# A change to a kernel

A Trainium2 kernel in raw Bass. Each change is traced through the code before it is run; then its result is given, and at the end why.

## The inputs

From the reference program:

~~~python
kernel_name = 'mk_decoder_postln_d1_seqx_r8_c48b53'
~~~

The reference program's inputs, by name, type and shape:

~~~text
x: float32 [64, 64, 256]
ctx_2048: float32 [64, 64, 256]
itok_BxS_0_1023: int32 [64, 64]
L0_attn_Wq: float32 [256, 2048]
L0_attn_Wk: float32 [256, 2048]
L0_attn_Wv: float32 [256, 2048]
L0_attn_Wproj: float32 [2048, 256]
L0_attn_q_rms_w: float32 [128]
L0_attn_k_rms_w: float32 [128]
L0_attn_subln_w: float32 [128]
L0_xattn_W_kvc: float32 [256, 64]
L0_xattn_W_dq: float32 [256, 96]
L0_xattn_W_uq: float32 [96, 2048]
L0_xattn_W_qr: float32 [96, 1024]
L0_xattn_W_uk: float32 [64, 2048]
L0_xattn_W_kr: float32 [64, 64]
L0_xattn_W_uv: float32 [64, 2048]
L0_xattn_W_o: float32 [2048, 256]
L0_ffn_w_gate: float32 [1024, 256]
L0_ffn_w_up: float32 [1024, 256]
L0_ffn_w_down: float32 [256, 1024]
~~~

## The kernel

This version passes the check below. Parts that the changes do not touch are left out, as marked.

~~~python
import concourse.bass as bass
from concourse import mybir
from concourse.alu_op_type import AluOpType as ALU
from contextlib import ExitStack
F32 = mybir.dt.float32
BF16 = mybir.dt.bfloat16
I32 = mybir.dt.int32
ACT = mybir.ActivationFunctionType
AX = mybir.AxisListType.X
P = 128
B, T, C = 64, 64, 256
TOK = B * T
H, D = 16, 128
CC = C // P
TILE = 512
NT = TOK // TILE
PB = TILE // P
NB = TOK // P
BT = TILE // T
KVC, QC, R = 64, 96, 64
HP = H // 2
DFF = 1024
FC = DFF // P
EPS = 1e-5
SCALE = (D + R) ** -0.5
# ... lines 26 to 31 stand in the diff
    if not isinstance(count, int) or count > 0:
        eng.wait_ge(sem, count)
def high(tile, rows, lo, hi):
    return tile[rows, lo:hi].bitcast(BF16)[:, 1::2]
def slots(eng, slot, heads, inner=NT, lags=4):
    last = heads * inner
    for j in range(inner):
        slot(0, j, j, lambda lag: lag <= j)
    with eng.Fori(1, heads) as h:
        for j in range(inner):
            slot(h, j, h * inner + j, lambda lag: True)
    for j in range(lags - 1):
        slot(heads, j, last + j, lambda lag: lag > j)
def at(tile, i):
    return tile[:, i] if isinstance(i, int) else tile[:, bass.ds(i, 1)].squeeze(1)
def build(nc, a, out):
    ctx = ExitStack()
    with ctx:
        def sem(name):
            return ctx.enter_context(nc.semaphore(name))
        def sb(name, shape, dt, where=ctx):
            return where.enter_context(nc.sbuf_tensor(name, shape, dt))
# ... lines 54 to 137 stand in the diff
    ntop, total = sb("ntop", [P, PB], F32), sb("total", [P, PB], F32)
    mean_sq, r = sb("mean_sq", [P, 2 * PB], F32), sb("r", [P, 2 * PB], F32)
    def ps(name, n=TILE):
# ... lines 141 to 146 stand in the diff
    s_qsql, s_ksql, s_ysql = sem("a_qsql"), sem("a_ksql"), sem("a_ysql")
# ... lines 148 to 162 stand in the diff
                for b in range(PB):
# ... lines 164 to 176 stand in the diff
                    row_square_sums(PB, y_sq, y_sql).then_inc(s_yss, 1)
                if has(1):
                    wait(pe, s_qe, n)
                    wait(pe, s_kn, n)
                    wait(pe, s_ve, n)
                    for b in range(PB):
                        blk = slice(b * P, (b + 1) * P)
                        last = nc.tensor.matmul(svP[:, blk], q[:, (j - 1) % 2, blk], kn[:, blk], start=True, stop=True)
                    last.then_inc(s_s, 1)
                if has(2):
                    wait(pe, s_exp, n - 1)
                    wait(pe, s_ye, n - 2)
                    for b in range(PB):
                        last = nc.tensor.transpose(pyP[:, b * P:(b + 1) * P], probs[:, b, :], ident[:, :])
                    last.then_inc(s_pt, 1)
# ... lines 192 to 202 stand in the diff
                    wait(pe, s_qsql, n + 1)
                    wait(pe, s_mean, n)
                    row_square_sums(0, q_sq, q_sql).then_inc(s_qss, 1)
                    wait(pe, s_ksql, n + 1)
                    nc.tensor.matmul(kssP[:, :], ones[:, :], high(k_sq, slice(None), 0, TILE), start=True, stop=False)
# ... lines 208 to 216 stand in the diff
                    wait(pe, s_bias, n)
                    for b in range(PB):
# ... lines 219 to 232 stand in the diff
                    nc.scalar.activation(q_sq[:, :], qP[:, :], ACT.Square).then_inc(s_qsq, 1)
                    wait(act, s_s, n - 1)
                    nc.scalar.activation(q[:, j % 2, :], qP[:, :], ACT.Copy).then_inc(s_qe, 1)
                    wait(act, s_k, n + 1)
                    wait(act, s_kss, n)
                    nc.scalar.activation(k_sq[:, :], kP[:, :], ACT.Square).then_inc(s_ksq, 1)
                if has(1) or has(3):
                    cols = slice(0 if has(1) else PB, 2 * PB if has(3) else PB)
                    wait(act, s_mean, n)
                    if has(2):
                        wait(act, s_bias, n - 1)
                    wait(act, s_acc, n - 3)
                    nc.scalar.activation(r[:, cols], mean_sq[:, cols], ACT.Ln).then_inc(s_rln, 1)
                    wait(act, s_rln, n)
                    nc.scalar.activation(r[:, cols], r[:, cols], ACT.Exp, scale=-0.5).then_inc(s_r, 1)
                if has(2):
# ... lines 249 to 254 stand in the diff
                    wait(act, s_eps, n - 1)
                    for b in range(PB):
                        last = nc.scalar.activation(probs[:, b, :], scores[:, b, :], ACT.Exp, bias=ntop[:, b:b + 1], accum_out=total[:, b:b + 1])
                    last.then_inc(s_exp, 1)
                if has(0):
                    wait(act, s_kss, n + 1)
                    wait(act, s_kn, n)
                    nc.scalar.activation(rk[:, :], kssP[:, :], ACT.Ln, bias=eps_col[:, :], scale=1.0 / D).then_inc(s_kln, 1)
                    wait(act, s_kln, n + 1)
                    nc.scalar.activation(rk[:, :], rk[:, :], ACT.Exp, scale=-0.5).then_inc(s_rk, 1)
                if has(2):
                    wait(act, s_y, n - 1)
                    wait(act, s_yss, n - 2)
                    nc.scalar.activation(y_sq[:, :], pyP[:, :], ACT.Square).then_inc(s_ysq, 1)
# ... lines 269 to 281 stand in the diff
                        wait(dve, s_qss, n)
                    if has(3):
                        wait(dve, s_yss, n - 2)
                        wait(dve, s_eps, n - 2)
                    wait(dve, s_rln, n - 1)
# ... lines 287 to 293 stand in the diff
                    for b in range(PB):
                        last = nc.vector.scalar_tensor_tensor(scores[:, b, :], svP[:, b * P:(b + 1) * P], r[:, b:b + 1], row, ALU.mult, ALU.add)
# ... lines 296 to 303 stand in the diff
                    for b in range(PB):
                        acc = X[:, jj * PB + b, :]
                        last = nc.vector.scalar_tensor_tensor(acc, projP[:, b * C:(b + 1) * C], r[:, PB + b:PB + b + 1], acc, ALU.mult, ALU.add)
                    last.then_inc(s_acc, 1)
                if has(1):
                    wait(dve, s_exp, n)
                    wait(dve, s_mean, n)
                    nc.vector.scalar_tensor_tensor(eps_qy[:, (j - 1) % 2, PB:2 * PB], total[:, :], EPS, total[:, :], ALU.mult, ALU.mult).then_inc(s_eps, 1)
                if has(0):
# ... lines 313 to 324 stand in the diff
                    low_part(y_sql, y_sq).then_inc(s_ysql, 1)
                    wait(pool, s_ye, n - 2)
                    wait(pool, s_proj, n - 3)
                    low_part(yl, y).then_inc(s_yl, 1)
                if has(0):
                    wait(pool, s_qsq, n + 1)
                    wait(pool, s_qss, n)
                    low_part(q_sql, q_sq).then_inc(s_qsql, 1)
# ... lines 333 to 339 stand in the diff
    gap, rstd, shift = sb(tag + "_gap", [P, NB], F32), sb(tag + "_rstd", [P, NB], F32), sb(tag + "_shift", [P, NB], F32)
    s_stats, s_small, s_ln, s_rstd, s_shift = (sem(f"{tag}_{n}") for n in ("stats", "small", "ln", "rstd", "shift"))
    s_dve, s_act, s_out = sem(tag + "_dve"), sem(tag + "_act"), sem(tag + "_out")
    own = PB // 2
    with nc.Block() as block:
        @block.vector
        def _(dve):
            with dve.Fori(0, NT) as j:
                for b in range(PB):
                    nc.vector.bn_stats(at(stats, j * PB + b), at(X, j * PB + b)).then_inc(s_stats, 1)
            dve.wait_ge(s_stats, NB)
            nc.vector.tensor_tensor(mean[:, :], stats[:, :, 1], stats[:, :, 4], ALU.add).then_inc(s_small, 1)
            nc.vector.tensor_tensor(gap[:, :], stats[:, :, 1], stats[:, :, 4], ALU.subtract).then_inc(s_small, 1)
            nc.vector.tensor_tensor(var[:, :], stats[:, :, 2], stats[:, :, 5], ALU.add).then_inc(s_small, 1)
            dve.wait_ge(s_small, 3)
            nc.vector.tensor_scalar(mean[:, :], mean[:, :], 0.5, None, ALU.mult).then_inc(s_small, 1)
            nc.vector.scalar_tensor_tensor(gap[:, :], gap[:, :], 0.25, gap[:, :], ALU.mult, ALU.mult).then_inc(s_small, 1)
            dve.wait_ge(s_small, 5)
            nc.vector.scalar_tensor_tensor(var[:, :], var[:, :], 1.0 / C, gap[:, :], ALU.mult, ALU.add).then_inc(s_small, 1)
            dve.wait_ge(s_rstd, 1)
            nc.vector.scalar_tensor_tensor(shift[:, :], mean[:, :], -1.0, rstd[:, :], ALU.mult, ALU.mult).then_inc(s_shift, 1)
# ... lines 361 to 367 left out
        def _(act):
            nc.scalar.preload_act_table_set(EXP_LN)
            act.wait_ge(s_small, 6)
            nc.scalar.activation(rstd[:, :], var[:, :], ACT.Ln, bias=eps_col[:, :]).then_inc(s_ln, 1)
            act.wait_ge(s_ln, 1)
            nc.scalar.activation(rstd[:, :], rstd[:, :], ACT.Exp, scale=-0.5).then_inc(s_rstd, 1)
            act.wait_ge(s_shift, 1)
            with act.Fori(0, NT) as j:
                for b in range(own, PB):
                    x = at(X, j * PB + b)
                    last = nc.scalar.activation(x, x, ACT.Identity, bias=shift[:, bass.ds(j * PB + b, 1)],
                                                scale=rstd[:, bass.ds(j * PB + b, 1)])
                last.then_inc(s_act, 1)
        if out is not None:
            @block.sync
            def _(sp):
                dst = out.rearrange("(n p) c -> p n c", p=P)
                with sp.Fori(0, NT) as j:
                    sp.wait_ge(s_dve, j + 1)
# ... lines 387 to 401 stand in the diff
        def ps(name, n=TILE):
# ... lines 403 to 422 stand in the diff
            qrs_v = qrs[:, :].rearrange("p (g k) -> p g k", g=HP)
            splits = [(dqf[:, :, :], lambda k: dq[:, k]), (kvf[:, :, :], lambda k: kvw[:, k]),
                      (qr_v, lambda k: WQ[0:QC, k, :, 1, :]),
                      (qrs_v, lambda k: WQ[0:QC, k, :, 2, :]),
# ... lines 427 to 448 stand in the diff
                    nc.gpsimd.memset(qc[:, :, :], 0.0)
# ... lines 450 to 456 stand in the diff
                    for h in range(H):
                        o = KVC * (h % 2)
                        last = nc.tensor.matmul(BP_[o:o + KVC, (h // 2) * C:(h // 2 + 1) * C], uvT[:, h, :], wo[:, h, :], start=True, stop=True)
# ... lines 460 to 466 stand in the diff
                            act.wait_ge(s_A, 1)
                        if src is foldB:
                            act.wait_ge(s_B, 1)
# ... lines 470 to 484 stand in the diff
        kvP, krP, ksP, tkP, qcP = ps("kvP"), ps("krP"), ps("ksP"), ps("tkP"), ps("qcP")
        xtP = ps("xtP", CC * TILE)
        n_ = ("chi", "clo", "kv", "kf", "kr", "krr", "kss", "kf2", "khi", "klo", "tk", "tke", "xt", "xhi", "xlo", "qc", "qhi", "qlo", "krs")
        t_ = {n: sem("xp_" + n) for n in n_}
        with nc.Block() as block:
            @block.sync
            def _(sp):
                src = a["ctxT"].rearrange("(c p) t -> p c t", p=P)
                for j in range(NT):
                    if j:
                        sp.wait_ge(t_["clo"], j)
                    sp.dma_start(ctxf[:, :, :], src[:, :, j * TILE:(j + 1) * TILE]).then_inc(s_ctx, 16)
            @block.tensor
            def _(pe):
                for j in range(NT):
# ... lines 500 to 534 left out
                    nc.tensor.matmul(ksP[R:P, :], wkr[:, R:2 * R], kf[0:KVC, :], start=True, stop=True).then_inc(t_["kr"], 1)
            @block.scalar
            def _(act):
                for j in range(NT):
                    tok = slice(j * TILE, (j + 1) * TILE)
                    act.wait_ge(s_ctx, 16 * (j + 1))
                    if j:
                        act.wait_ge(t_["tk"], j)
                    nc.scalar.activation(ctxT[:, 0], ctxf[:, :, :], ACT.Copy).then_inc(t_["chi"], 1)
# ... lines 544 to 546 left out
                    nc.scalar.activation(x1T[:, 0], xtP[:, :].rearrange("p (c t) -> p c t", c=CC), ACT.Copy).then_inc(t_["xhi"], 1)
# ... lines 548 to 550 left out
                    nc.scalar.activation(kf[0:KVC, :], kvP[0:KVC, :], ACT.Copy).then_inc(t_["kf"], 1)
# ... lines 552 to 554 left out
                    nc.scalar.activation(KV[T:P, j * PB:(j + 1) * PB, KVC:P], tk[T:P], ACT.Copy).then_inc(t_["tke"], 1)
                    act.wait_ge(t_["qc"], j + 1)
                    nc.scalar.activation(qc[0:QC, 0, tok], qcP[0:QC, :], ACT.Copy).then_inc(t_["qhi"], 1)
                    act.wait_ge(t_["kf2"], j + 1)
                    nc.scalar.activation(kh[:, 0, tok], kf[:, :], ACT.Copy).then_inc(t_["khi"], 1)
            @block.vector
            def _(dve):
                def over_batches(k):
                    return tabs[R:P, k, :].unsqueeze(1).to_broadcast([R, BT, T])
                for j in range(NT):
                    tok = slice(j * TILE, (j + 1) * TILE)
                    dve.wait_ge(t_["chi"], j + 1)
                    nc.vector.tensor_tensor(ctxT[:, 1], ctxf[:, :, :], ctxT[:, 0], ALU.subtract).then_inc(t_["clo"], 1)
                    dve.wait_ge(t_["xhi"], j + 1)
                    nc.vector.tensor_tensor(x1T[:, 1], xtP[:, :].rearrange("p (c t) -> p c t", c=CC), x1T[:, 0], ALU.subtract).then_inc(t_["xlo"], 1)
                    dve.wait_ge(t_["qhi"], j + 1)
                    nc.vector.tensor_tensor(qc[0:QC, 1, tok], qcP[0:QC, :], qc[0:QC, 0, tok], ALU.subtract).then_inc(t_["qlo"], 1)
# ... lines 572 to 585 left out
    probsT = sb("x_probsT", [P, TILE], F32)
# ... lines 587 to 589 left out
    def ps(name, n=TILE):
        return part.enter_context(nc.psum_tensor(name, [P, n], F32))
    qP = [ps("xq0"), ps("xq1"), ps("xq2")]
    sP, ptP, oP = ps("xsP"), ps("xptP"), ps("xoP")
    projP = ps("xprojP", PB * C)
    s_q, s_s, s_pt, s_o, s_proj = (sem("c_" + n) for n in ("q", "s", "pt", "o", "proj"))
    s_lat, s_rot, s_qh, s_ql, s_bias, s_top, s_exp, s_inv, s_norm = (sem("c_" + n) for n in ("lat", "rot", "qh", "ql", "bias", "top", "exp", "inv", "norm"))
    s_pte, s_oe, s_ol, s_acc = (sem("c_" + n) for n in ("pte", "oe", "ol", "acc"))
    with nc.Block() as block:
        @block.tensor
        def _(pe):
            def slot(g, j, n, has):
# ... lines 602 to 644 left out
        def _(act):
            def slot(g, j, n, has):
                if has(5):
                    wait(act, s_o, n - 4)
                    wait(act, s_proj, n - 5)
                    src = oP[:, :].rearrange("p (b i t) -> p b i t", b=PB, i=2)
                    dst = oT[:, :].rearrange("p (b q t) -> p b q t", b=PB, q=2)
# ... lines 652 to 677 left out
        def _(dve):
            def slot(g, j, n, has):
# ... lines 680 to 710 left out
        def _(pool):
            def slot(g, j, n, has):
                if has(3):
                    wait(pool, s_inv, n - 2)
                    p_ = probs[:, (j - 3) % 2]
                    nc.gpsimd.tensor_tensor(p_, p_, inv[:, :].unsqueeze(2).to_broadcast([P, BT, T]), ALU.mult).then_inc(s_norm, 1)
                if has(5):
                    wait(pool, s_oe, n - 4)
                    wait(pool, s_proj, n - 5)
                    nc.gpsimd.tensor_tensor(oTl[:, :], oT[:, :], high(oT, slice(None), 0, TILE), ALU.subtract).then_inc(s_ol, 1)
                if has(1):
                    s = (j - 1) % 2
                    wait(pool, s_lat, n)
                    wait(pool, s_qh, n)
                    wait(pool, s_s, n - 2)
                    flat = qh[:, s].rearrange("p b i t -> p (b i t)")
                    nc.gpsimd.tensor_tensor(qhl[:, s, :], flat, flat.bitcast(BF16)[:, 1::2], ALU.subtract).then_inc(s_ql, 1)
            slots(pool, slot, HP, lags=7)
def feed_forward(nc, a, X, ident, sem, sb, part):
# ... lines 730 to 736 left out
    with ExitStack() as own:
        def tmp(name, shape, dt=F32):
            return own.enter_context(nc.sbuf_tensor(name, shape, dt))
        wf = [tmp("wgf", [P, CC, DFF]), tmp("wuf", [P, CC, DFF]), tmp("wdf", [P, FC, C])]
        wq = [wg, wu, wd]
        ones = tmp("onesf", [P, P])
# ... lines 743 to 745 left out
        sumP = own.enter_context(nc.psum_tensor("wsumP", [P, TILE], F32))
        tP = [own.enter_context(nc.psum_tensor(f"xqP{i}", [P, CC * TILE], BF16)) for i in range(2)]
        s_ld, s_d, s_ones, s_sum, s_sumP, s_t, s_te, s_xq, s_id = (sem("fp_" + n) for n in ("ld", "dve", "ones", "sum", "sumP", "t", "te", "xq", "id"))
        with nc.Block() as block:
            @block.sync
            def _(sp):
                sp.dma_start(wf[0][:, :, :], a["wgT"].rearrange("(c p) n -> p c n", p=P)).then_inc(s_ld, 16)
                sp.dma_start(wf[1][:, :, :], a["wuT"].rearrange("(c p) n -> p c n", p=P)).then_inc(s_ld, 16)
                sp.dma_start(wf[2][:, :, :], a["wdT"].rearrange("(c p) n -> p c n", p=P)).then_inc(s_ld, 16)
            @block.vector
            def _(dve):
# ... lines 757 to 784 left out
            def _(pe):
                pe.wait_ge(s_xq, 1)
                pe.wait_ge(s_id, 1)
                for j in range(NT):
                    if j >= 2:
                        pe.wait_ge(s_te, j - 1)
                    for c in range(CC):
                        for b in range(PB):
                            last = nc.tensor.transpose(tP[j % 2][:, c * TILE + b * P:c * TILE + (b + 1) * P],
                                                       xq[:, j * PB + b, c * P:(c + 1) * P], identb[:, :])
                    last.then_inc(s_t, 1)
                pe.wait_ge(s_sum, 3)
                pe.wait_ge(s_ones, 1)
                nc.tensor.matmul(sumP[:, 0:3], ones[:, :], sums[:, :], start=True, stop=True).then_inc(s_sumP, 1)
            @block.scalar
            def _(act):
                for j in range(NT):
                    act.wait_ge(s_t, j + 1)
                    nc.scalar.activation(xqT[:, :, j * TILE:(j + 1) * TILE], tP[j % 2][:, :].rearrange("p (c t) -> p c t", c=CC), ACT.Copy).then_inc(s_te, 1)
# ... lines 804 to 812 left out
    s_sig, s_h, s_max, s_sc, s_inv, s_dsc, s_hm, s_te, s_y = (sem("f_" + n) for n in ("sig", "h", "max", "sc", "inv", "dsc", "hm", "te", "y"))
    def column(tile, n):
        return tile[:, n:n + 1] if isinstance(n, int) else tile[:, bass.ds(n, 1)]
    with nc.Block() as block:
        @block.tensor
        def _(pe):
            def slot(g, j, n, has):
# ... lines 820 to 834 left out
                if has(3):
                    wait(pe, s_te, n - 2)
                    wait(pe, s_y, n - 3)
# ... lines 838 to 842 left out
        def _(act):
            def slot(g, j, n, has):
                if has(0):
                    wait(act, s_g, n + 1)
                    wait(act, s_h, n - 1)
                    nc.scalar.activation(sig[:, j % 2, :], gP[:, :], ACT.Sigmoid, scale=column(gsc, n)).then_inc(s_sig, 1)
                if has(1):
                    s, jj = (j - 1) % 2, (j - 1) % UN
                    wait(act, s_inv, n)
                    wait(act, s_t, n - 2)
                    nc.scalar.activation(hm[:, s, :], hs[:, s, :], ACT.Identity, bias=magic[:, :], scale=hinv[:, jj:jj + 1]).then_inc(s_hm, 1)
                if has(2):
                    wait(act, s_t, n - 1)
                    wait(act, s_dn, n - 3)
                    nc.scalar.activation(hqT[:, j % 2, :], tP[:, :], ACT.Copy, bias=-MAGIC).then_inc(s_te, 1)
            slots(act, slot, NB // UN, UN)
        @block.vector
        def _(dve):
            def slot(g, j, n, has):
                if has(0):
# ... lines 863 to 865 left out
                    nc.vector.scalar_tensor_tensor(hs[:, j % 2, :], uP[:, :], column(usc, n), sig[:, j % 2, :],
                                                   ALU.mult, ALU.mult).then_inc(s_h, 1)
# ... lines 868 to 870 left out
                    nc.vector.tensor_scalar(hsc[:, j:j + 1], hsc[:, j:j + 1], EPS, 1.0 / 127.0, ALU.max, ALU.mult).then_inc(s_sc, 1)
                    wait(dve, s_sc, n + 1)
                    nc.vector.reciprocal(hinv[:, j:j + 1], hsc[:, j:j + 1]).then_inc(s_inv, 1)
                    nc.vector.tensor_scalar(dsc[:, j:j + 1], hsc[:, j:j + 1], wsc[:, 2:3], None, ALU.mult).then_inc(s_dsc, 1)
                if has(3):
# ... lines 876 to 879 left out
                    nc.vector.scalar_tensor_tensor(x, dP[:, 0:C], dsc[:, jj:jj + 1], x, ALU.mult, ALU.add).then_inc(s_y, 1)
            slots(dve, slot, NB // UN, UN)
def constants():
# ... lines 883 to 887 left out
    bias = np.where(dist >= 0, -dist[:, None, :].transpose(1, 0, 2) * slopes[:, None, None], NEG)
    bias = np.where(same, bias, NEG).transpose(1, 0, 2).reshape(P, H * P)
    half = R // 2
# ... lines 891 to 893 left out
    rope = np.tile(np.concatenate([cos * SCALE, sin * SCALE, cos, sin], axis=1), (2, 1))
    keys = np.tile(np.arange(T) + LOOKBACK / 2, (P, 1))
    return {"ident": np.eye(P, dtype=np.float32), "bias": bias.astype(np.float32),
            "rope": rope.astype(np.float32), "keys": keys.astype(np.float32)}
def kernel(**inputs):
    import numpy as np
    import concourse.bacc as bacc
    from concourse.bass_utils import run_bass_kernel_spmd
    nc = bacc.Bacc("TRN2", target_bir_lowering=False, num_devices=1)
    x = np.asarray(inputs["x"])
# ... lines 904 to 910 stand in the diff
    W_qr, W_kr = np.asarray(inputs["L0_xattn_W_qr"]), np.asarray(inputs["L0_xattn_W_kr"])
    arrays["qrs"] = W_qr.reshape(QC, H, R)[:, :, swap].reshape(QC, H * R)
    arrays["wkr"] = np.concatenate([W_kr, W_kr[:, swap]], axis=1)
    for short, name in (("uqT", "L0_xattn_W_uq"), ("ukT", "L0_xattn_W_uk"), ("uvT", "L0_xattn_W_uv"),
                        ("wgT", "L0_ffn_w_gate"), ("wuT", "L0_ffn_w_up"), ("wdT", "L0_ffn_w_down")):
        arrays[short] = np.asarray(inputs[name]).T
    arrays.update(constants())
    arrays = {n: np.ascontiguousarray(v) for n, v in arrays.items()}
# ... lines 919 to 923 left out
~~~

## The check

Each version is built for the chip and then run in the instruction-level simulator with its race detector on. The run must end, and the outputs must be finite and agree with the reference within bounds. A version can fail by a data race, a semaphore race, a deadlock, NaN or inf, wrong values, a read of memory that it has not written, or a refusal by the build. The simulator fills memory that was never written with NaN and refuses most reads of bytes that still belong to an earlier tile.

## Change 1, to the kernel above

~~~diff
--- before.py
+++ after.py
@@ -26,6 +26,7 @@
 NEG = -1e30
 EXP_LN = "natural_log_exp_and_others"
 LOOKBACK = 8
+WCOLS = 3 * CC * D + C
 MAGIC = 12582912.0
 PASSES = ((0, 0), (0, 1), (1, 0))
 def wait(eng, sem, count):
@@ -54,84 +55,33 @@
         X = sb("X", [P, NB, C], F32)
         ident = sb("ident", [P, P], F32)
         eps_col = sb("eps_col", [P, 1], F32)
+        late = cross_weights(a, sem, sb)
         with ExitStack() as part:
-            self_attention(nc, a, X, ident, eps_col, sem, lambda n, s, d: sb(n, s, d, part), part)
+            self_attention(nc, a, X, ident, eps_col, late, sem, lambda n, s, d: sb(n, s, d, part), part)
         with ExitStack() as part:
             layer_norm(nc, X, eps_col, sem, lambda n, s, d: sb(n, s, d, part), "ln1")
         with ExitStack() as part:
-            cross_attention(nc, a, X, ident, sem, lambda n, s, d: sb(n, s, d, part), part)
+            cross_attention(nc, a, X, ident, late, sem, lambda n, s, d: sb(n, s, d, part), part)
         with ExitStack() as part:
             layer_norm(nc, X, eps_col, sem, lambda n, s, d: sb(n, s, d, part), "ln2")
         with ExitStack() as part:
             feed_forward(nc, a, X, ident, sem, lambda n, s, d: sb(n, s, d, part), part)
         with ExitStack() as part:
             layer_norm(nc, X, eps_col, sem, lambda n, s, d: sb(n, s, d, part), "ln3", out)
-def self_attention(nc, a, X, ident, eps_col, sem, sb, part):
-    W = sb("W", [P, 2, 3, CC, H * D], BF16)
+def self_attention(nc, a, X, ident, eps_col, late, sem, sb, part):
     xT = sb("xT", [P, 2, CC, TOK], BF16)
-    Wp = sb("Wp", [P, 2, H, C], BF16)
+    W = sb("W", [P, 2, 2, WCOLS], BF16)
+    x_stage = sb("x_stage", [P, 2, CC, TILE], F32)
+    w_stage = sb("w_stage", [P, WCOLS], F32)
     bias = sb("bias", [P, H, P], F32)
     qkw = sb("qkw", [P, 4], F32)
     ones = sb("ones", [P, P], BF16)
     eps_qy = sb("eps_qy", [P, 2, 2 * PB], F32)
-    with ExitStack() as own:
-        stage = own.enter_context(nc.sbuf_tensor("stage", [P, 2, 2 * CC * TOK // 4], F32))
-        s_const, s_x = sem("s_const"), sem("s_x")
-        s_st = [sem("s_stage0"), sem("s_stage1")]
-        s_hi, s_lo, s_scaled, s_w = sem("s_stage_hi"), sem("s_stage_lo"), sem("s_wproj_scaled"), sem("s_qkw")
-        half = TOK // 2
-        ROW = CC * H * D
-        loads = []
-        for i in range(2):
-            loads.append((a["xT"].rearrange("(c p) t -> p c t", p=P)[:, :, i * half:(i + 1) * half],
-                          [xT[:, k, :, i * half:(i + 1) * half] for k in range(2)], CC))
-        for i, n in enumerate(("L0_attn_Wq", "L0_attn_Wk", "L0_attn_Wv")):
-            loads.append((a[n].rearrange("(c p) n -> p c n", p=P), [W[:, k, i] for k in range(2)], CC))
-        loads.append((a["L0_attn_Wproj"].rearrange("(h p) n -> p h n", p=P), [Wp[:, k] for k in range(2)], H))
-        def staged(i):
-            return stage[:, i % 2].rearrange("p (c n) -> p c n", c=loads[i][2])
-        with nc.Block() as block:
-            @block.sync
-            def _(sp):
-                for i, (src, _, _) in enumerate(loads):
-                    if i >= 2:
-                        sp.wait_ge(s_lo, i - 1)
-                    sp.dma_start(staged(i), src).then_inc(s_st[i % 2], 16)
-                    if i == 0:
-                        for k, n in enumerate(("q_rms_w", "k_rms_w", "subln_w")):
-                            sp.dma_start(qkw[:, k:k + 1], a["L0_attn_" + n].rearrange("(p o) -> p o", o=1)).then_inc(s_const, 16)
-                        sp.dma_start(ident[:, :], a["ident"]).then_inc(s_const, 16)
-                        sp.dma_start(bias[:, :, :], a["bias"].rearrange("p (h n) -> p h n", h=H)).then_inc(s_const, 16)
-                sp.dma_start(X[:, :, :], a["x"].rearrange("(n p) c -> p n c", p=P)).then_inc(s_x, 16)
-                sp.wait_ge(s_x, 16)
-            @block.scalar
-            def _(act):
-                for i, (_, dst, _) in enumerate(loads):
-                    act.wait_ge(s_st[i % 2], 16 * (i // 2 + 1))
-                    if i == len(loads) - 1:
-                        act.wait_ge(s_scaled, 1)
-                    nc.scalar.activation(dst[0], staged(i), ACT.Copy).then_inc(s_hi, 1)
-            @block.vector
-            def _(dve):
-                nc.vector.memset(ones[:, :], 1.0)
-                nc.vector.memset(eps_col[:, :], EPS)
-                nc.vector.memset(eps_qy[:, :, :], EPS)
-                dve.wait_ge(s_const, 5 * 16)
-                nc.vector.scalar_tensor_tensor(qkw[:, 3:4], qkw[:, 0:1], D ** -0.5, qkw[:, 1:2],
-                                               ALU.mult, ALU.mult).then_inc(s_w, 1)
-                for i, (_, dst, _) in enumerate(loads):
-                    dve.wait_ge(s_st[i % 2], 16 * (i // 2 + 1))
-                    if i == len(loads) - 1:
-                        nc.vector.tensor_scalar(stage[:, i % 2], stage[:, i % 2], qkw[:, 2:3], None,
-                                                ALU.mult).then_inc(s_scaled, 1)
-                    dve.wait_ge(s_hi, i + 1)
-                    nc.vector.tensor_tensor(dst[1], staged(i), dst[0], ALU.subtract).then_inc(s_lo, 1)
     q_sq, k_sq, y_sq = sb("q_sq", [P, TILE], F32), sb("k_sq", [P, TILE], F32), sb("y_sq", [P, TILE], F32)
     q_sql, k_sql, y_sql = sb("q_sql", [P, TILE], BF16), sb("k_sql", [P, TILE], BF16), sb("y_sql", [P, TILE], BF16)
     q, rk, kn = sb("q", [P, 2, TILE], F32), sb("rk", [P, TILE], F32), sb("kn", [P, TILE], F32)
     y, yl = sb("y", [P, TILE], F32), sb("yl", [P, TILE], BF16)
-    VB = 4
-    v = sb("v", [P, VB, PB, D], F32)
+    v = sb("v", [P, 2, PB, D], F32)
     scores = sb("scores", [P, PB, P], F32)
     probs = sb("probs", [P, PB, P], F32)
     probsT = sb("probsT", [P, TILE], F32)
@@ -141,6 +91,10 @@
         return part.enter_context(nc.psum_tensor(name, [P, n], F32))
     qP, kP, kssP, svP, pyP, qyssP = ps("qP"), ps("kP"), ps("kssP"), ps("svP"), ps("pyP"), ps("qyssP")
     projP = ps("projP", PB * C)
+    s_const, s_init, s_qkw, s_biasld, s_xtok = (sem("a_" + n) for n in ("const", "init", "qkw", "biasld", "xtok"))
+    s_xld = [sem("a_xld0"), sem("a_xld1")]
+    s_xhi, s_xlo = sem("a_xhi"), sem("a_xlo")
+    s_wld, s_wsc, s_whi, s_wlo = sem("a_wld"), sem("a_wsc"), sem("a_whi"), sem("a_wlo")
     s_q, s_k, s_v, s_s, s_pt, s_y, s_proj = (sem("a_" + n) for n in ("q", "k", "v", "s", "pt", "y", "proj"))
     s_qss, s_kss, s_yss = sem("a_qss"), sem("a_kss"), sem("a_yss")
     s_qsq, s_ksq, s_ysq = sem("a_qsq"), sem("a_ksq"), sem("a_ysq")
@@ -148,15 +102,48 @@
     s_kln, s_rk, s_kn, s_mean, s_rln, s_r = (sem("a_" + n) for n in ("kln", "rk", "kn", "mean", "rln", "r"))
     s_qe, s_ve, s_ye, s_yl, s_pte = (sem("a_" + n) for n in ("qe", "ve", "ye", "yl", "pte"))
     s_bias, s_top, s_exp, s_eps, s_acc = (sem("a_" + n) for n in ("bias", "top", "exp", "eps", "acc"))
+    STEPS = 2 * NT
+    def weight(parity, z, i, c):
+        return W[:, parity, z, (i * CC + c) * D:(i * CC + c + 1) * D]
+    def next_head(g, j):
+        return 2 * g + j // NT + 1 if j % NT == 4 else None
     with nc.Block() as block:
+        @block.sync
+        def _(sp):
+            xsrc = a["xT"].rearrange("(c p) t -> p c t", p=P)
+            def load_x(i):
+                sp.dma_start(x_stage[:, i % 2], xsrc[:, :, i * TILE:(i + 1) * TILE]).then_inc(s_xld[i % 2], 16)
+            def load_w(h):
+                sp.dma_start(w_stage[:, :], a["wqkvp"][h * P:(h + 1) * P, :] if isinstance(h, int)
+                             else a["wqkvp"][bass.ds(h * P, P), :]).then_inc(s_wld, 16)
+            load_x(0)
+            load_w(0)
+            for k, n in enumerate(("q_rms_w", "k_rms_w", "subln_w")):
+                sp.dma_start(qkw[:, k:k + 1], a["L0_attn_" + n].rearrange("(p o) -> p o", o=1)).then_inc(s_const, 16)
+            sp.dma_start(ident[:, :], a["ident"]).then_inc(s_const, 16)
+            load_x(1)
+            sp.dma_start(bias[:, :, :], a["bias"].rearrange("p (h n) -> p h n", h=H)).then_inc(s_biasld, 16)
+            sp.wait_ge(s_wlo, 1)
+            load_w(1)
+            sp.wait_ge(s_xlo, 1)
+            load_x(2)
+            sp.dma_start(X[:, :, :], a["x"].rearrange("(n p) c -> p n c", p=P)).then_inc(s_xtok, 16)
+            for i in range(3, NT):
+                sp.wait_ge(s_xlo, i - 1)
+                load_x(i)
+            for dst, src, signal in late["loads"]:
+                sp.dma_start(dst, src).then_inc(signal, 16)
+            with sp.Fori(2, H + 1) as h:
+                sp.wait_ge(s_wlo, h)
+                load_w(h)
         @block.tensor
         def _(pe):
-            def project(dst, w, h, tok):
+            def project(dst, i, parity, tok):
                 last = None
                 for c in range(CC):
-                    for i, (u, z) in enumerate(PASSES):
-                        last = nc.tensor.matmul(dst[:, :], W[:, u, w, c, bass.ds(h * D, D)], xT[:, z, c, tok],
-                                                start=(c == 0 and i == 0), stop=(c == CC - 1 and i == 2))
+                    for k, (u, z) in enumerate(PASSES):
+                        last = nc.tensor.matmul(dst[:, :], weight(parity, u, i, c), xT[:, z, c, tok],
+                                                start=(c == 0 and k == 0), stop=(c == CC - 1 and k == 2))
                 return last
             def row_square_sums(col, sq, low):
                 last = None
@@ -164,13 +151,18 @@
                     for i, part_ in enumerate((high(sq, slice(None), b * P, (b + 1) * P), low[:, b * P:(b + 1) * P])):
                         last = nc.tensor.matmul(qyssP[:, col + b:col + b + 1], part_, ones[:, 0:1], start=(i == 0), stop=(i == 1))
                 return last
-            def slot(h, j, n, has):
-                tok = slice(j * TILE, (j + 1) * TILE)
-                if has(0):
+            def slot(g, j, n, has):
+                t, parity = j % NT, j // NT
+                tok = slice(t * TILE, (t + 1) * TILE)
+                if has(0):
+                    if isinstance(n, int) and n == t:
+                        wait(pe, s_xlo, t + 1)
+                    if t == 0:
+                        wait(pe, s_wlo, 2 * g + parity + 1)
                     wait(pe, s_qe, n)
-                    project(qP, 0, h, tok).then_inc(s_q, 1)
+                    project(qP, 0, parity, tok).then_inc(s_q, 1)
                     wait(pe, s_kn, n)
-                    project(kP, 1, h, tok).then_inc(s_k, 1)
+                    project(kP, 1, parity, tok).then_inc(s_k, 1)
                 if has(3):
                     wait(pe, s_ysql, n - 2)
                     wait(pe, s_mean, n - 1)
@@ -192,11 +184,10 @@
                 if has(3):
                     wait(pe, s_yl, n - 2)
                     wait(pe, s_acc, n - 3)
-                    wp = [at(Wp[:, z], h if j >= 3 else h - 1) for z in range(2)]
                     for b in range(PB):
                         for i, (u, z) in enumerate(PASSES):
                             y_part = high(y, slice(None), b * P, (b + 1) * P) if u == 0 else yl[:, b * P:(b + 1) * P]
-                            last = nc.tensor.matmul(projP[:, b * C:(b + 1) * C], y_part, wp[z],
+                            last = nc.tensor.matmul(projP[:, b * C:(b + 1) * C], y_part, W[:, (j - 3) // NT % 2, z, 3 * CC * D:],
                                                     start=(i == 0), stop=(i == 2))
                     last.then_inc(s_proj, 1)
                 if has(0):
@@ -208,9 +199,8 @@
                     nc.tensor.matmul(kssP[:, :], ones[:, :], k_sql[:, :], start=False, stop=True).then_inc(s_kss, 1)
                 if has(2):
                     wait(pe, s_pte, n - 1)
-                    vb = (j - 2) % VB
-                    for b in range(PB):
-                        last = nc.tensor.matmul(pyP[:, b * P:(b + 1) * P], v[:, vb, b, :], probsT[:, b * P:(b + 1) * P],
+                    for b in range(PB):
+                        last = nc.tensor.matmul(pyP[:, b * P:(b + 1) * P], v[:, j % 2, b, :], probsT[:, b * P:(b + 1) * P],
                                                 start=True, stop=True)
                     last.then_inc(s_y, 1)
                 if has(0):
@@ -219,14 +209,21 @@
                         for c in range(CC):
                             for i, (u, z) in enumerate(PASSES):
                                 last = nc.tensor.matmul(svP[:, b * D:(b + 1) * D],
-                                                        xT[:, u, c, j * TILE + b * P:j * TILE + (b + 1) * P],
-                                                        W[:, z, 2, c, bass.ds(h * D, D)],
+                                                        xT[:, u, c, t * TILE + b * P:t * TILE + (b + 1) * P], weight(parity, z, 2, c),
                                                         start=(c == 0 and i == 0), stop=(c == CC - 1 and i == 2))
                     last.then_inc(s_v, 1)
-            slots(pe, slot, H)
+            pe.wait_ge(s_init, 1)
+            pe.wait_ge(s_const, 4 * 16)
+            slots(pe, slot, H // 2, STEPS)
         @block.scalar
         def _(act):
-            def slot(h, j, n, has):
+            def high_x(i):
+                act.wait_ge(s_xld[i % 2], 16 * (i // 2 + 1))
+                nc.scalar.activation(xT[:, 0, :, i * TILE:(i + 1) * TILE], x_stage[:, i % 2], ACT.Copy).then_inc(s_xhi, 1)
+            def high_w(h, parity):
+                wait(act, s_wsc, h + 1)
+                nc.scalar.activation(W[:, parity, 0, :], w_stage[:, :], ACT.Copy).then_inc(s_whi, 1)
+            def slot(g, j, n, has):
                 if has(0):
                     wait(act, s_q, n + 1)
                     wait(act, s_qss, n)
@@ -249,6 +246,13 @@
                     wait(act, s_pt, n - 1)
                     wait(act, s_y, n - 2)
                     nc.scalar.activation(probsT[:, :], pyP[:, :], ACT.Copy).then_inc(s_pte, 1)
+                if has(0):
+                    if isinstance(n, int) and n == j and j + 1 < NT:
+                        high_x(j + 1)
+                    h = next_head(g, j)
+                    if h is not None:
+                        wait(act, s_proj, NT * (h - 1))
+                        high_w(h, (j // NT + 1) % 2)
                 if has(1):
                     wait(act, s_top, n)
                     wait(act, s_pt, n - 1)
@@ -269,13 +273,40 @@
                     wait(act, s_proj, n - 2)
                     nc.scalar.activation(y[:, :], pyP[:, :], ACT.Copy).then_inc(s_ye, 1)
             nc.scalar.preload_act_table_set(EXP_LN)
-            slots(act, slot, H)
+            act.wait_ge(s_init, 1)
+            high_x(0)
+            high_w(0, 0)
+            slots(act, slot, H // 2, STEPS)
         @block.vector
         def _(dve):
-            def slot(h, j, n, has):
+            def low_x(i):
+                dve.wait_ge(s_xhi, i + 1)
+                nc.vector.tensor_tensor(xT[:, 1, :, i * TILE:(i + 1) * TILE], x_stage[:, i % 2], xT[:, 0, :, i * TILE:(i + 1) * TILE],
+                                        ALU.subtract).then_inc(s_xlo, 1)
+            def scale_w(h):
+                wait(dve, s_wld, 16 * (h + 1))
+                wp = w_stage[:, 3 * CC * D:]
+                nc.vector.tensor_scalar(wp, wp, qkw[:, 2:3], None, ALU.mult).then_inc(s_wsc, 1)
+            def make_mask(i):
+                mask, segf, keys, s_m = late["mask"], late["segf"], late["keys"], late["s_mask"]
+                m = mask[:, i * BT:(i + 1) * BT, :]
+                if i == 0:
+                    dve.wait_ge(late["s_seg"], 3 * 16)
+                    nc.vector.tensor_copy(segf[:, :], late["seg"][:, :]).then_inc(s_m, 1)
+                dve.wait_ge(s_m, 3 * i + 1)
+                nc.vector.tensor_tensor(m, segf[:, i * BT:(i + 1) * BT].unsqueeze(2).to_broadcast([P, BT, T]),
+                                        keys[:, :].unsqueeze(1).to_broadcast([P, BT, T]), ALU.subtract).then_inc(s_m, 1)
+                dve.wait_ge(s_m, 3 * i + 2)
+                nc.vector.tensor_tensor(m, m, m, ALU.mult).then_inc(s_m, 1)
+                dve.wait_ge(s_m, 3 * i + 3)
+                nc.vector.tensor_scalar(m, m, (LOOKBACK / 2) ** 2, NEG, ALU.is_gt, ALU.mult).then_inc(s_m, 1)
+            def slot(g, j, n, has):
                 if has(1):
                     wait(dve, s_v, n)
-                    nc.vector.tensor_copy(v[:, (j - 1) % VB], svP[:, :].rearrange("p (b d) -> p b d", b=PB)).then_inc(s_ve, 1)
+                    wait(dve, s_y, n - 2)
+                    nc.vector.tensor_copy(v[:, (j - 1) % 2], svP[:, :].rearrange("p (b d) -> p b d", b=PB)).then_inc(s_ve, 1)
+                if has(0) and next_head(g, j) is not None:
+                    scale_w(next_head(g, j))
                 if has(1) or has(3):
                     cols = slice(0 if has(1) else PB, 2 * PB if has(3) else PB)
                     if has(1):
@@ -287,7 +318,9 @@
                     nc.vector.scalar_tensor_tensor(mean_sq[:, cols], qyssP[:, cols], 1.0 / D, eps_qy[:, (j - 1) % 2, cols],
                                                    ALU.mult, ALU.add).then_inc(s_mean, 1)
                 if has(1):
-                    row = at(bias, h if j >= 1 else h - 1)
+                    row = at(bias, 2 * g + (j - 1) // NT)
+                    if isinstance(n, int) and n == 1:
+                        dve.wait_ge(s_biasld, 16)
                     wait(dve, s_s, n)
                     wait(dve, s_r, n)
                     wait(dve, s_exp, n - 1)
@@ -296,8 +329,12 @@
                     last.then_inc(s_bias, 1)
                     wait(dve, s_bias, n)
                     nc.vector.tensor_reduce(ntop[:, :], scores[:, :, :], AX, ALU.max, negate=True).then_inc(s_top, 1)
+                if has(0) and isinstance(n, int) and n == j and j + 1 < NT:
+                    low_x(j + 1)
                 if has(3):
                     jj = (j - 3) % NT
+                    if isinstance(n, int) and n == 3:
+                        dve.wait_ge(s_xtok, 16)
                     wait(dve, s_proj, n - 2)
                     wait(dve, s_r, n)
                     wait(dve, s_acc, n - 3)
@@ -313,12 +350,26 @@
                     wait(dve, s_rk, n + 1)
                     wait(dve, s_s, n)
                     nc.vector.scalar_tensor_tensor(kn[:, :], kP[:, :], qkw[:, 3:4], rk[:, :], ALU.mult, ALU.mult).then_inc(s_kn, 1)
-            slots(dve, slot, H)
+                    if isinstance(n, int) and n == j and j >= NT:
+                        make_mask(j - NT)
+            nc.vector.memset(ones[:, :], 1.0)
+            nc.vector.memset(eps_qy[:, :, :], EPS)
+            nc.vector.memset(eps_col[:, :], EPS).then_inc(s_init, 1)
+            low_x(0)
+            dve.wait_ge(s_const, 4 * 16)
+            nc.vector.scalar_tensor_tensor(qkw[:, 3:4], qkw[:, 0:1], D ** -0.5, qkw[:, 1:2],
+                                           ALU.mult, ALU.mult).then_inc(s_qkw, 1)
+            scale_w(0)
+            dve.wait_ge(s_qkw, 1)
+            slots(dve, slot, H // 2, STEPS)
         @block.gpsimd
         def _(pool):
             def low_part(dst, src):
                 return nc.gpsimd.tensor_tensor(dst[:, :], src[:, :], high(src, slice(None), 0, TILE), ALU.subtract)
-            def slot(h, j, n, has):
+            def low_w(h, parity):
+                wait(pool, s_whi, h + 1)
+                nc.gpsimd.tensor_tensor(W[:, parity, 1, :], w_stage[:, :], W[:, parity, 0, :], ALU.subtract).then_inc(s_wlo, 1)
+            def slot(g, j, n, has):
                 if has(3):
                     wait(pool, s_ysq, n - 2)
                     wait(pool, s_yss, n - 3)
@@ -333,7 +384,11 @@
                     wait(pool, s_ksq, n + 1)
                     wait(pool, s_kss, n)
                     low_part(k_sql, k_sq).then_inc(s_ksql, 1)
-            slots(pool, slot, H)
+                    h = next_head(g, j)
+                    if h is not None:
+                        low_w(h, (j // NT + 1) % 2)
+            low_w(0, 0)
+            slots(pool, slot, H // 2, STEPS)
 def layer_norm(nc, X, eps_col, sem, sb, tag, out=None):
     stats = sb(tag + "_stats", [P, NB, 6], F32)
     mean, var = sb(tag + "_mean", [P, NB], F32), sb(tag + "_var", [P, NB], F32)
@@ -387,15 +442,36 @@
                     sp.wait_ge(s_act, j + 1)
                     sp.dma_start(dst[:, bass.ds(j * PB, PB), :], X[:, bass.ds(j * PB, PB), :]).then_inc(s_out, 16)
                 sp.wait_ge(s_out, 16 * NT)
-def cross_attention(nc, a, X, ident, sem, sb, part):
+def cross_weights(a, sem, sb):
+    okv = sb("okv", [P, H * (C + 2 * KVC)], F32)
+    wo = okv[:, 0:H * C].rearrange("p (h n) -> p h n", h=H)
+    ukT = okv[:, H * C:H * (C + KVC)].rearrange("p (h n) -> p h n", h=H)
+    uvT = okv[:, H * (C + KVC):].rearrange("p (h n) -> p h n", h=H)
+    uqT = sb("uqT", [P, H, QC], F32)
+    qr, qrs = sb("qr", [QC, H * R], F32), sb("qrs", [QC, H * R], F32)
+    dqf, kvf, wkr = sb("dqf", [P, CC, QC], F32), sb("kvf", [P, CC, KVC], F32), sb("wkr", [KVC, 2 * R], F32)
+    tabs = sb("tabs", [P, 4, T], F32)
+    mask = sb("mask", [P, B, T], F32)
+    seg, segf, keys = sb("seg", [P, B], I32), sb("segf", [P, B], F32), sb("keys", [P, T], F32)
+    s_w, s_seg = sem("l_weights"), sem("l_seg")
+    def by_rows(name):
+        return a[name].rearrange("(h p) n -> p h n", p=P)
+    loads = [(keys[:, :], a["keys"], s_seg), (seg[0:T, :], a["segT"], s_seg), (seg[T:P, :], a["segT"], s_seg),
+             (dqf[:, :, :], by_rows("L0_xattn_W_dq"), s_w), (kvf[:, :, :], by_rows("L0_xattn_W_kvc"), s_w),
+             (wkr[:, :], a["wkr"], s_w), (tabs[:, :, :], a["rope"].rearrange("p (k t) -> p k t", k=4), s_w),
+             (uqT[:, :, :], by_rows("uqT"), s_w), (ukT, by_rows("ukT"), s_w), (uvT, by_rows("uvT"), s_w),
+             (wo, by_rows("L0_xattn_W_o"), s_w), (qr[:, :], a["L0_xattn_W_qr"], s_w), (qrs[:, :], a["qrs"], s_w)]
+    return {"okv": okv, "wo": wo, "ukT": ukT, "uvT": uvT, "uqT": uqT, "qr": qr, "qrs": qrs, "dqf": dqf, "kvf": kvf, "wkr": wkr,
+            "tabs": tabs, "mask": mask, "seg": seg, "segf": segf, "keys": keys, "loads": loads,
+            "s_weights": s_w, "weights": 10 * 16, "s_seg": s_seg, "s_mask": sem("l_mask")}
+def cross_attention(nc, a, X, ident, late, sem, sb, part):
     qc = sb("qc", [P, 2, TOK], BF16)
     kh = sb("kh", [P, 2, TOK], BF16)
     KV = sb("KV", [P, NB, P], F32)
     WQ = sb("WQ", [P, 2, HP, 3, P], BF16)
     WB = sb("WB", [P, 2, HP, C], BF16)
-    mask = sb("mask", [P, B, T], F32)
-    tabs = sb("tabs", [P, 4, T], F32)
-    s_setup = sem("x_setup")
+    wo, uqT, ukT, uvT, qr, qrs, dqf, kvf, wkr, tabs, mask = (late[n] for n in (
+        "wo", "uqT", "ukT", "uvT", "qr", "qrs", "dqf", "kvf", "wkr", "tabs", "mask"))
     with ExitStack() as own:
         def tmp(name, shape, dt=F32):
             return own.enter_context(nc.sbuf_tensor(name, shape, dt))
@@ -403,20 +479,13 @@
             return own.enter_context(nc.psum_tensor(name, [P, n], F32))
         ctxf, ctxT = tmp("ctxf", [P, CC, TILE]), tmp("ctxT", [P, 2, CC, TILE], BF16)
         x1T = tmp("x1T", [P, 2, CC, TILE], BF16)
-        dqf, dq = tmp("dqf", [P, CC, QC]), tmp("dq", [P, 2, CC, QC], BF16)
-        kvf, kvw = tmp("kvf", [P, CC, KVC]), tmp("kvw", [P, 2, CC, KVC], BF16)
-        wkr = tmp("wkr", [KVC, 2 * R])
-        uqT, ukT, uvT = tmp("uqT", [P, H, QC]), tmp("ukT", [P, H, KVC]), tmp("uvT", [P, H, KVC])
-        wo = tmp("wo", [P, H, C])
-        qr, qrs = tmp("qr", [QC, H * R]), tmp("qrs", [QC, H * R])
+        dq, kvw = tmp("dq", [P, 2, CC, QC], BF16), tmp("kvw", [P, 2, CC, KVC], BF16)
         kf, ksw = tmp("kf", [P, TILE]), tmp("ksw", [P, TILE])
-        seg, segf, keys = tmp("seg", [P, B], I32), tmp("segf", [P, B]), tmp("keys", [P, T])
-        s_ld, s_ctx = sem("x_loads"), sem("x_ctx")
-        n_loads = 16
+        s_ld, s_ctx = late["s_weights"], sem("x_ctx")
         with ExitStack() as fold:
             AP_ = fold.enter_context(nc.psum_tensor("foldA", [P, H * KVC], F32))
             BP_ = fold.enter_context(nc.psum_tensor("foldB", [P, HP * C], F32))
-            s_A, s_B, s_whi, s_wlo, s_z, s_m = (sem("x_" + n) for n in ("A", "B", "whi", "wlo", "zero", "mask"))
+            s_A, s_B, s_whi, s_wlo, s_z = (sem("x_" + n) for n in ("A", "B", "whi", "wlo", "zero"))
             foldA = AP_[0:QC, :].rearrange("p (g k) -> p g k", g=HP)
             foldB = BP_[:, :].rearrange("p (g c) -> p g c", g=HP)
             qr_v = qr[:, :].rearrange("p (g k) -> p g k", g=HP)
@@ -427,22 +496,6 @@
                       (foldA, lambda k: WQ[0:QC, k, :, 0, :]),
                       (foldB, lambda k: WB[:, k])]
             with nc.Block() as block:
-                @block.sync
-                def _(sp):
-                    loads = [(dqf[:, :, :], a["L0_xattn_W_dq"].rearrange("(c p) n -> p c n", p=P)),
-                             (kvf[:, :, :], a["L0_xattn_W_kvc"].rearrange("(c p) n -> p c n", p=P)),
-                             (wkr[:, :], a["wkr"]),
-                             (uqT[:, :, :], a["uqT"].rearrange("(h p) n -> p h n", p=P)),
-                             (ukT[:, :, :], a["ukT"].rearrange("(h p) n -> p h n", p=P)),
-                             (uvT[:, :, :], a["uvT"].rearrange("(h p) n -> p h n", p=P)),
-                             (wo[:, :, :], a["L0_xattn_W_o"].rearrange("(h p) n -> p h n", p=P)),
-                             (qr[:, :], a["L0_xattn_W_qr"]), (qrs[:, :], a["qrs"]),
-                             (tabs[:, :, :], a["rope"].rearrange("p (k t) -> p k t", k=4)),
-                             (keys[:, :], a["keys"]),
-                             (seg[0:T, :], a["segT"]), (seg[T:P, :], a["segT"])]
-                    for dst, src in loads:
-                        sp.dma_start(dst, src).then_inc(s_ld, 16)
-                    assert len(loads) == 13
                 @block.gpsimd
                 def _(pool):
                     nc.gpsimd.memset(WQ[:, :, :, :, :], 0.0).then_inc(s_z, 1)
@@ -450,7 +503,7 @@
                     nc.gpsimd.memset(KV[:, :, :], 0.0)
                 @block.tensor
                 def _(pe):
-                    pe.wait_ge(s_ld, 13 * 16)
+                    pe.wait_ge(s_ld, late["weights"])
                     for h in range(H):
                         last = nc.tensor.matmul(AP_[0:QC, h * KVC:(h + 1) * KVC], uqT[:, h, :], ukT[:, h, :], start=True, stop=True)
                     last.then_inc(s_A, 1)
@@ -460,7 +513,7 @@
                     last.then_inc(s_B, 1)
                 @block.scalar
                 def _(act):
-                    act.wait_ge(s_ld, 13 * 16)
+                    act.wait_ge(s_ld, late["weights"])
                     act.wait_ge(s_z, 1)
                     for i, (src, dst) in enumerate(splits):
                         if src is foldA:
@@ -470,15 +523,7 @@
                         nc.scalar.activation(dst(0), src, ACT.Copy).then_inc(s_whi, 1)
                 @block.vector
                 def _(dve):
-                    dve.wait_ge(s_ld, 13 * 16)
-                    nc.vector.tensor_copy(segf[:, :], seg[:, :]).then_inc(s_m, 1)
-                    dve.wait_ge(s_m, 1)
-                    nc.vector.tensor_tensor(mask[:, :, :], segf[:, :].unsqueeze(2).to_broadcast([P, B, T]),
-                                            keys[:, :].unsqueeze(1).to_broadcast([P, B, T]), ALU.subtract).then_inc(s_m, 1)
-                    dve.wait_ge(s_m, 2)
-                    nc.vector.tensor_tensor(mask[:, :, :], mask[:, :, :], mask[:, :, :], ALU.mult).then_inc(s_m, 1)
-                    dve.wait_ge(s_m, 3)
-                    nc.vector.tensor_scalar(mask[:, :, :], mask[:, :, :], (LOOKBACK / 2) ** 2, NEG, ALU.is_gt, ALU.mult).then_inc(s_m, 1)
+                    dve.wait_ge(s_ld, late["weights"])
                     for i, (src, dst) in enumerate(splits):
                         dve.wait_ge(s_whi, i + 1)
                         nc.vector.tensor_tensor(dst(1), src, dst(0), ALU.subtract).then_inc(s_wlo, 1)
@@ -904,7 +949,10 @@
     arrays = {"x": x.reshape(TOK, C), "xT": x.reshape(TOK, C).T,
               "ctxT": np.asarray(inputs["ctx_2048"]).reshape(TOK, C).T,
               "segT": np.asarray(inputs["itok_BxS_0_1023"]).T}
-    for name in ("L0_attn_Wq", "L0_attn_Wk", "L0_attn_Wv", "L0_attn_Wproj", "L0_attn_q_rms_w", "L0_attn_k_rms_w",
+    heads = [np.asarray(inputs["L0_attn_" + n]).reshape(CC, P, H, D).transpose(2, 1, 0, 3).reshape(H, P, CC * D) for n in ("Wq", "Wk", "Wv")]
+    heads = np.concatenate(heads + [np.asarray(inputs["L0_attn_Wproj"]).reshape(H, D, C)], axis=2)
+    arrays["wqkvp"] = np.concatenate([heads, heads[:1]]).reshape((H + 1) * P, WCOLS)
+    for name in ("L0_attn_q_rms_w", "L0_attn_k_rms_w",
                  "L0_attn_subln_w", "L0_xattn_W_dq", "L0_xattn_W_kvc", "L0_xattn_W_o", "L0_xattn_W_qr"):
         arrays[name] = np.asarray(inputs[name])
     swap = np.concatenate([np.arange(R // 2, R), np.arange(R // 2)])
~~~

### Trace

1. Hunks in order.
- Constants: `WCOLS = 3*2*128 + 256 = 1024`.
- `build`: `cross_weights` allocates for the whole kernel; `late` is passed on.
- `self_attention` head: the staging Block goes. `W` becomes [P,2,2,1024] by head parity; `x_stage`, `w_stage` are new; `v` shrinks from 4 slots to 2.
- New semaphores: const, init, qkw, biasld, xtok, xld0/1, xhi, xlo, wld, wsc, whi, wlo.
- New sync stream; PE, ACT, DVE and Pool slots run as 8 pairs of heads by 16 steps.
- `cross_attention`: loads and mask leave; waits use `late["weights"]`.
- Host: `wqkvp` packs 17 blocks of 128 rows.

2. Space. `late`: okv 24576, uqT 6144, qr and qrs 8192, dqf 768, kvf 512, wkr 512, tabs 1024, mask 16384, three small 768: 58880. With X, ident and eps_col: 92164. Self-attention adds xT 32768, W 8192, x_stage 8192, w_stage 4096, bias 8192 and about 31 KB of working tiles: about 185 KB, under the roughly 208 KiB usable on trn2 (the Trainium skill, SBUF page). In cross attention the persistent tiles bring 161796 and the setup temporaries 17664: 179460. The working tiles at lines 572 to 585 are not fully printed; about 50 KB is left for them. The FFN grows by the same `late` bytes onto a printed need near 75 KB.

3. Removed block: which waits went? The Block's end ordered ident, bias, X, ones, eps_col, eps_qy, qkw, xT and W.
- ident: `pe.wait_ge(s_const, 4 * 16)`, four DMAs, the full count.
- bias: `dve.wait_ge(s_biasld, 16)` at n = 1, its first read.
- X: `dve.wait_ge(s_xtok, 16)` at n = 3, its first accumulate.
- ones and eps_col: `s_init` rides on the third memset. VectorE's queue is strict FIFO, and the increment is attached to an engine instruction, which fires on completion; `ones` is the first memset.
- eps_qy: DVE itself waits for `s_qkw`, set by a still later DVE instruction.
- qkw[:,3]: the same wait, before any `kn`.

4. x tiles. `load_x(0)` and `load_x(1)` fill slots 0 and 1. `load_x(2)` waits `s_xlo >= 1`; `load_x(7)` waits `s_xlo >= 6`, so tile 5 has left slot 1. Each parity has its own semaphore with one DMA in flight, so 16, 32, 48, 64 are unambiguous. ACT does `high_x(j + 1)` in slot j for j = 0..6, DVE does `low_x(j + 1)` in the same slot with `s_xhi >= j + 2`, and PE at n = t waits `s_xlo >= t + 1`. In slot 0 ACT reaches `high_x(1)` after q and k of tile 0, which need only `low_x(0)` and `low_w(0, 0)`, both made in the prologue. No cycle there.

5. Startup circle? ACT waits s_init (DVE's first work), then high_x(0); DVE low_x(0), then const, then scale_w(0); ACT high_w(0) on `s_wsc >= 1`; Pool low_w(0) on `s_whi >= 1`; SP passes `s_wlo >= 1`. The chain is straight.

6. w_stage. Head h is loaded after `s_wlo >= h`, meaning Pool's subtraction of head h-1 is complete; that followed ACT's copy and DVE's scaling. `scale_w` waits 16*(h+1): 16 for h = 0, 32 for h = 1, 272 for h = 16, one DMA in flight. Loads are 0, 1 and Fori 2..16: 17. Uses are the prologue and `next_head` at j = 4 and j = 12 in 8 pairs: 1 + 16 = 17. Head 16 reads rows 2048..2175, which exist because `heads[:1]` is appended.

7. Does refilling W overwrite weights still read? Head h goes to the parity of head h-2. ACT waits `s_proj >= 8*(h-1)`. For h = 2, slot 12: s_proj 8 means units 0..7 are projected, all of head 0; their Q, K, V matmuls were issued earlier and matmuls complete in program order. For h = 16: 120, units 0..119, head 14 finished. The low half follows through `s_whi`. The count is reached in PE slot 8(h-1)+2, two slots before the wait, so it does not stall the ring.

8. Parity reads. The projection uses `(j - 3) // NT % 2`: j = 0..2 gives -1 % 2 = 1, head 2g-1; j = 3..10 gives 0; j = 11..15 gives 1. Tail g = 8, j = 0..2 gives 1, head 15. PE's wait at j = 0 is 2g+1 and at j = 8 is 2g+2. The bias row at j = 0 is 2g-1, at j = 8 is 2g, at j = 9 is 2g+1, and 15 in the tail. X blocks use `(j - 3) % NT`, right for 16 steps.

9. v with two slots. The write is `(j - 1) % 2` for unit n-1; the read `j % 2` is unit n-2, the same residue. Old contents are unit n-3, read in PE slot n-1, after which s_y = n-2; `wait(dve, s_y, n - 2)` matches exactly. Does it close a cycle? PE slot n-1 reaches that matmul after `s_mean >= n-1` and `s_pte >= n-2`, made by DVE and ACT in slot n-1 or earlier. Nothing in it needs DVE slot n.

10. Order inside a weight slot, n = 12. Pool blocks in `low_w` after ysql, yl, qsql and ksql, so PE and ACT have what they need. ACT's `high_w` follows pte, which needs PE's transpose; that needs exp of slot 11 and ye of the preceding slots. DVE's `scale_w` comes before its mean, with only the DMA awaited. SP reaches `load_w(2)` once s_xlo is 6 (DVE slot 4) and s_wlo is 2 (Pool slot 4), before slot 12. This drains.

11. Layout. `transpose(2, 1, 0, 3)` makes head, partition, c, d, matching `(i*CC + c)*D`; Wproj's head block has rows d and 256 columns at 768. Scaling by `qkw[:, 2:3]` per row d matches the former scaling of the `(h p)` layout. Pool's subtraction takes fp32 and bf16 from SBUF only, so its lack of PSUM access is not touched.

12. Mask. i = 0..7 at n = 8..15, 8 batches each, 64 in all. Semaphore values: copy 1, then 2, 3, 4; i = 1 starts at wait 4, and so on. seg and keys: three DMAs, 48. No SP wait before them needs slot 8.

13. Cross. Signals to `s_w`: dqf, kvf, wkr, tabs, uqT, ukT, uvT, wo, qr, qrs = 10, equal to 160. PE, ACT and DVE each wait for all of it. Mask writes lie in an earlier Block. `s_setup`, `n_loads` and the mask's `s_m` vanish; no printed line still uses those of `cross_attention`, though some lines are left out.

14. Weighing: no fault was met. The riskiest new access is ACT and Pool rewriting `W` while PE runs, closed by `wait(act, s_proj, NT * (h - 1))`; next is the halved `v`, closed by `wait(dve, s_y, n - 2)`. Remaining doubt lies in unprinted tiles and names. The forecast is that the version passes.

Verdict before the run: it passes the check (chance of passing: 85 in 100).

### Result

The version passed the check.

## Why change 1 passed

A near version deadlocked:

~~~text
DeadlockException: Deadlock detected!
simulate(): machine quiescent with 53 timeline(s) still parked — deadlock:
  core 0 I-181: parked on SemWait { wait: SyncWait { sync_type: semaphore, id: 135, ant_name: Some("a_mean"), wait_mode: sem_ge_imm, wait_value: Some(1), wait_reg: None }, receive_overhead_ns: 29 }
~~~

From that version to this one:

~~~diff
--- before.py
+++ after.py
@@ -243,4 +243,8 @@
                     wait(act, s_rln, n)
                     nc.scalar.activation(r[:, cols], r[:, cols], ACT.Exp, scale=-0.5).then_inc(s_r, 1)
+                if has(2):
+                    wait(act, s_pt, n - 1)
+                    wait(act, s_y, n - 2)
+                    nc.scalar.activation(probsT[:, :], pyP[:, :], ACT.Copy).then_inc(s_pte, 1)
                 if has(0):
                     if isinstance(n, int) and n == j and j + 1 < NT:
@@ -250,8 +254,4 @@
                         wait(act, s_proj, NT * (h - 1))
                         high_w(h, (j // NT + 1) % 2)
-                if has(2):
-                    wait(act, s_pt, n - 1)
-                    wait(act, s_y, n - 2)
-                    nc.scalar.activation(probsT[:, :], pyP[:, :], ACT.Copy).then_inc(s_pte, 1)
                 if has(1):
                     wait(act, s_top, n)
@@ -306,9 +306,6 @@
                     wait(dve, s_y, n - 2)
                     nc.vector.tensor_copy(v[:, (j - 1) % 2], svP[:, :].rearrange("p (b d) -> p b d", b=PB)).then_inc(s_ve, 1)
-                if has(0):
-                    if next_head(g, j) is not None:
-                        scale_w(next_head(g, j))
-                    if isinstance(n, int) and n == j and j + 1 < NT:
-                        low_x(j + 1)
+                if has(0) and next_head(g, j) is not None:
+                    scale_w(next_head(g, j))
                 if has(1) or has(3):
                     cols = slice(0 if has(1) else PB, 2 * PB if has(3) else PB)
@@ -333,4 +330,6 @@
                     wait(dve, s_bias, n)
                     nc.vector.tensor_reduce(ntop[:, :], scores[:, :, :], AX, ALU.max, negate=True).then_inc(s_top, 1)
+                if has(0) and isinstance(n, int) and n == j and j + 1 < NT:
+                    low_x(j + 1)
                 if has(3):
                     jj = (j - 3) % NT
~~~

The easiest place to break is where the x-tile split sits among each slot's other work. ACT issues `high_x(j + 1)` after the `Ln`/`Exp` on `r`, and that `Ln` waits `wait(act, s_mean, n)`. DVE's `low_x(j + 1)` waits `s_xhi >= j + 2`, so it must come after DVE's own `s_mean` increment.

Here it does: `low_x(j + 1)` follows the reduction that raises `s_top`. ACT's path to `high_x` needs nothing later from DVE in that slot, and its wait on `s_top` comes after `high_x`.

The near version called `low_x(j + 1)` before the mean. Slot 0 survives, because neither engine has a mean there. In slot 1 DVE waits for `s_xhi >= 3`. Only `high_x(0)` and `high_x(1)` are done, so the count is 2. `high_x(2)` stands behind ACT's wait for `s_mean >= 1`, which DVE would raise next.

The message shows a wait on `a_mean` for 1. ACT has this wait at n = 1, and PE has the same wait at n = 1; the message does not name the engine. The rule comes from the code: each engine follows its program order, and the two orders form a cycle. Moving the `probsT` copy is not needed to explain this, since `has(2)` is false in slot 1.

On a chip. No chip run of this version is shown, and a pass in the simulator leaves that open.

The trace in hindsight. The forecast was right. No step pairs `low_x` with DVE's mean. Step 4 matched the `s_xhi` counts but followed the engines' order only for slot 0 ("In slot 0 ACT reaches `high_x(1)`"); slot 1, where a mean first lies between, was not run. Step 10 examined order for weights only.

One figure in step 2 is false: "onto a printed need near 75 KB". The printed feed-forward SBUF tiles are `wf`, 24576 bytes, and `ones`, 512, so 25088; the rest is left out. Its cross-attention room also rested on left-out lines. The pass settles both space doubts for the build, and the doubt about unprinted uses of removed names.

To carry over. When staged work is spread into a software-pipelined slot on several engines, check for each cross-engine wait that the producer's path to its increment needs nothing the waiting engine issues later. Run the first slot in which another lag joins, not only slot 0.
